# A change to a kernel

A Trainium2 kernel in Tile for eight cores. Each change is traced through the code before it is run; then its result is given, and at the end why.

## The inputs

From the reference program:

~~~python
kernel_name = 'mk_adj_resnorm_d2_adj_r2_e39ee8'
~~~

The reference program's inputs, by name, type and shape, before any split over the cores:

~~~text
x: bfloat16 [4096, 128]
adj: bfloat16 [4096, 4096]
L0_gnn_d_list: bfloat16 [3, 4096]
L0_gnn_weight: bfloat16 [128, 128]
L0_gnn_filt: bfloat16 [3, 4096]
L0_gnn_bias: bfloat16 [128]
L1_gnn_W_in: bfloat16 [128, 128]
L1_gnn_W_out: bfloat16 [128, 128]
~~~

## The kernel

This version passes the check below.

~~~python
import concourse.bass as bass
from concourse import mybir
from concourse.replica_groups import get_cc_xor_peer_info
from concourse.masks import make_identity
F32 = mybir.dt.float32
BF = mybir.dt.bfloat16
ACTF = mybir.ActivationFunctionType
ALU = mybir.AluOpType
AX = mybir.AxisListType
ET = mybir.EngineType
GROUPS = [list(range(8))]
EPS = 1e-5
def input_shard_spec():
    return {}
def kernel(tc, ins, outs):
    nc = tc.nc
    x, adj = ins["x"], ins["adj"]
    w0, wi, wo = ins["L0_gnn_weight"], ins["L1_gnn_W_in"], ins["L1_gnn_W_out"]
    dl, fl, bias = ins["L0_gnn_d_list"], ins["L0_gnn_filt"], ins["L0_gnn_bias"]
    out = outs[0]
    adj_own = adj.rearrange("(q c b a e) j -> c q b a e j", q=4, c=8, b=2, a=32, e=2)
    x_own = x.rearrange("(q c b a e) f -> c q a b (e f)", q=4, c=8, b=2, a=32, e=2)
    x_all = x.rearrange("(q w a e) f -> q a w (e f)", q=4, w=16, a=32, e=2)
    dl_own = dl.rearrange("r (q c s) -> c (r q) s", q=4, c=8)
    fl_own = fl.rearrange("r (q c s) -> c (r q) s", q=4, c=8)
    out_v = out.rearrange("(q c b a e) f -> b q a c (e f)", q=4, c=8, b=2, a=32, e=2)
    with (
        tc.sbuf_pool(name="sb", bufs=1) as sb,
        tc.sbuf_pool(name="tmp", bufs=3) as tmp,
        tc.psum_pool(name="ps", bufs=1) as ps,
    ):
        def bank(n, shape=(128, 512), dt=F32):
            return ps.tile(list(shape), dt, name=f"bank{n}", tag=f"bank{n}")
        L = [[sb.tile([128, 4, 512], BF, name=f"L{k}_{g}") for g in range(2)] for k in range(4)]
        fill = sb.tile([128, 512], BF, name="fill")
        AT = sb.tile([128, 16, 16, 32], F32, name="AT")
        AN = sb.tile([128, 4, 4096], BF, name="AN")
        X = sb.tile([128, 16, 258], BF, name="X")
        XO = sb.tile([128, 4, 128], BF, name="XO")
        Tm = [sb.tile([128, 128], BF, name=f"Tm{k}") for k in range(4)]
        Tall = [sb.tile([128, 8, 128], BF, name=f"Tall{k}") for k in range(4)]
        X1b = [sb.tile([128, 130], BF, name=f"X1b{k}") for k in range(4)]
        X1T = [sb.tile([128, 2, 128], BF, name=f"X1T{h}") for h in range(2)]
        Ym = [sb.tile([128, 2, 128], BF, name=f"Ym{h}") for h in range(2)]
        Yall = [sb.tile([128, 8, 2, 128], BF, name=f"Yall{h}") for h in range(2)]
        Qp = [sb.tile([128, 8, 130], BF, name=f"Qp{q}") for q in range(4)]
        Qall = [sb.tile([128, 8, 130], BF, name=f"Qall{q}") for q in range(4)]
        QT = sb.tile([128, 4, 4, 32], BF, name="QT")
        W0 = sb.tile([128, 128], BF, name="W0")
        WI = sb.tile([128, 128], BF, name="WI")
        WO = sb.tile([128, 128], BF, name="WO")
        BI = sb.tile([1, 128], BF, name="BI")
        ones1 = sb.tile([1, 128], BF, name="ones1")
        ones12 = sb.tile([12, 1], F32, name="ones12")
        ident = sb.tile([128, 128], BF, name="ident")
        D = sb.tile([12, 128], BF, name="D")
        FL = sb.tile([12, 128], BF, name="FL")
        V = sb.tile([12, 128], F32, name="V")
        V2 = sb.tile([12, 2, 2, 4, 32], F32, name="V2")
        M4 = sb.tile([12, 4], F32, name="M4")
        S = sb.tile([128, 4], F32, name="S")
        G = [sb.tile([128, 256], BF, name=f"G{h}") for h in range(2)]
        Z = [sb.tile([128, 128], F32, name=f"Z{k}") for k in range(4)]
        eps = sb.tile([128, 1], F32, name="eps")
        dmy = sb.tile([128, 1], F32, name="dmy")
        rdeg = sb.tile([128, 4], F32, name="rdeg")
        Fm = [sb.tile([128, 2, 128], BF, name=f"Fm{b}") for b in range(2)]
        Fall = [sb.tile([128, 8, 2, 128], BF, name=f"Fall{b}") for b in range(2)]
        Y = [sb.tile([128, 128], F32, name=f"Y{k}") for k in range(4)]
        ATb = AT[:].rearrange("p w k c -> p w (k c)").bitcast(BF).rearrange("p w (i e) -> p w e i", e=2)
        def recip_deg(dst, deg, n):
            z = tmp.tile([128, n], F32, name="z")
            g = tmp.tile([128, n], F32, name="g")
            nc.vector.tensor_scalar(out=z[:], in0=deg, scalar1=0.0, scalar2=None, op0=ALU.is_le)
            nc.vector.scalar_tensor_tensor(out=g[:], in0=deg, scalar=0.0, in1=z[:], op0=ALU.max, op1=ALU.add)
            nc.vector.reciprocal(out=dst, in_=g[:])
        def ln_stats(srcs):
            st = tmp.tile([128, 2, 6], F32, name="st")
            mv = tmp.tile([128, 2, 2], F32, name="mv")
            sd = tmp.tile([128, 2], F32, name="sd")
            for m in range(2):
                nc.vector.bn_stats(out=st[:, m, :], in_=srcs[m])
            for m in range(2):
                nc.vector.bn_aggr(out=mv[:, m, :], in_=st[:, m, :])
            nc.scalar.activation(out=sd[:], in_=mv[:, :, 1], func=ACTF.Sqrt, bias=eps[:])
            return mv, sd
        def ln_apply(srcs, dsts, mv, sd):
            rs = tmp.tile([128, 2], F32, name="rs")
            nm = tmp.tile([128, 1], F32, name="nm")
            nc.vector.reciprocal(out=rs[:], in_=sd[:])
            nc.vector.scalar_tensor_tensor(
                out=nm[:], in0=mv[:, 1, 0:1], scalar=-1.0, in1=rs[:, 1:2], op0=ALU.mult, op1=ALU.mult
            )
            nc.vector.tensor_scalar(
                out=dsts[0], in0=srcs[0], scalar1=mv[:, 0, 0:1], scalar2=rs[:, 0:1], op0=ALU.subtract, op1=ALU.mult
            )
            nc.scalar.activation(out=dsts[1], in_=srcs[1], func=ACTF.Identity, scale=rs[:, 1:2], bias=nm[:])
        for b in range(2):
            nc.gpsimd.memset(Fall[b][:], 0.0)
        with (
            tc.manual_schedule(engines={ET.PE, ET.DVE, ET.Activation, ET.SP, ET.Pool}),
            tc.collective(
                replica_groups=GROUPS,
                shared_outs=[t[:] for t in (*Tall, *Yall, *Qall, *Fall)],
                sems=14,
            ) as cc,
        ):
            sems = cc.sems
            n_sent = [0]
            def send(dst, src, **pattern):
                sem = sems[n_sent[0]]
                n_sent[0] += 1
                inc = cc.remote_dma_broadcast_einops(dst[:], src, remote_sem=sem, **pattern)
                cc.wait_inc(sem, inc, acquire=[dst[:]])
            nc.vector.memset(X[:, :, 0:1], 1.0)
            nc.vector.memset(X[:, :, 257:258], 1.0)
            nc.gpsimd.memset(fill[:], 0.0)
            def keep_warm(n, b):
                junk = bank(b)
                for _ in range(n):
                    nc.tensor.matmul(junk[:], lhsT=fill[:, 0:128], rhs=fill[:], start=True, stop=True)
            def to_rank0(arm, r):
                chip = arm.logical - arm.logical % 8
                return get_cc_xor_peer_info(chip + r, r, node_id_4=arm.node_id_4)
            def gather(dst, src):
                sem = sems[n_sent[0]]
                n_sent[0] += 1
                for arm in tc.SwitchCoreId([ET.Pool]):
                    me = arm.logical % 8
                    peer = to_rank0(arm, me)
                    cc.remote_dma(
                        dst[:, me],
                        src[:],
                        remote_sem=sem,
                        pid=peer.peer_pid,
                        routing_id=peer.peer_routing_id,
                        dma_engine_mask=peer.peer_dma_mask,
                    )
                    if me == 0:
                        inc = sum(to_rank0(arm, r).peer_dma_mask.bit_count() for r in range(8))
                        cc.wait_inc(sem, inc, acquire=[dst[:]])
            for q in range(3):
                nc.scalar.dma_start(out=X[32 * q : 32 * q + 32, :, 1:257], in_=x_all[q])
            pid_s = nc.sync.partition_id()
            nc.sync.dma_start(out=D[:], in_=dl_own[bass.ds(pid_s, 1)].rearrange("o r s -> (o r) s"))
            nc.sync.dma_start(out=FL[:], in_=fl_own[bass.ds(pid_s, 1)].rearrange("o r s -> (o r) s"))
            for k in range(4):
                for g in range(2):
                    for q in range(4):
                        j0 = 1024 * q + 512 * g
                        nc.sync.dma_start(
                            out=L[k][g][32 * q : 32 * q + 32, :, :],
                            in_=adj_own[bass.ds(pid_s, 1), :, k // 2, :, k % 2, j0 : j0 + 512].rearrange(
                                "o q a j -> a (o q) j"
                            ),
                        )
                if k == 0:
                    nc.sync.dma_start(out=X[96:128, :, 1:257], in_=x_all[3])
            def load_rows(h, b, q):
                nc.sync.dma_start(
                    out=AN[32 * q : 32 * q + 32, 2 * b : 2 * b + 2, 2048 * h : 2048 * h + 2048],
                    in_=adj_own[bass.ds(pid_s, 1), q, b, :, :, 2048 * h : 2048 * h + 2048].rearrange(
                        "o a e j -> (o a) e j"
                    ),
                )
            for q in range(3):
                load_rows(0, 0, q)
            make_identity(nc, ident[:])
            pid_g = nc.gpsimd.partition_id()
            for q in range(4):
                nc.gpsimd.dma_start(
                    out=XO[32 * q : 32 * q + 32, :, :].rearrange("p (b e) f -> p b (e f)", b=2),
                    in_=x_own[bass.ds(pid_g, 1), q].rearrange("o a b f -> (o a) b f"),
                )
            nc.gpsimd.dma_start(out=W0[:], in_=w0[:, :])
            nc.gpsimd.dma_start(out=BI[:], in_=bias[:].unsqueeze(0))
            nc.gpsimd.dma_start(out=WI[:], in_=wi[:, :])
            nc.gpsimd.dma_start(out=WO[:], in_=wo[:, :])
            nc.vector.memset(eps[:], EPS)
            nc.scalar.activation(out=dmy[:], in_=eps[:], func=ACTF.Sqrt, bias=eps[:])
            nc.vector.memset(ones1[:], 1.0)
            nc.vector.memset(ones12[:], 1.0)
            for k in range(4):
                nc.vector.memset(X1b[k][:, 128:130], 1.0)
            for q in range(4):
                nc.vector.memset(Qp[q][:, :, 129:130], 0.0)
            nc.vector.tensor_reduce(
                out=M4[:], in_=ident[0:12, 0:12].rearrange("p (r q) -> p q r", r=3), axis=AX.X, op=ALU.add
            )
            nc.vector.tensor_tensor(out=V[:], in0=D[:], in1=D[:], op=ALU.mult)
            nc.vector.tensor_tensor(out=V[:], in0=V[:], in1=FL[:], op=ALU.mult)
            for q in range(4):
                nc.vector.tensor_scalar(
                    out=V2[:, :, :, q, :],
                    in0=V[:].rearrange("p (b a e) -> p b e a", b=2, e=2),
                    scalar1=M4[:, q : q + 1],
                    scalar2=None,
                    op0=ALU.mult,
                )
            keep_warm(8, 4)
            sps = bank(2, (128, 4))
            for k in range(4):
                nc.tensor.matmul(
                    sps[:, k : k + 1],
                    lhsT=V2[:, k // 2, k % 2].rearrange("p q a -> p (q a)"),
                    rhs=ones12[:],
                    start=True,
                    stop=True,
                )
            nc.scalar.copy(out=S[:], in_=sps[:])
            keep_warm(6, 4)
            def row_degree(k, acc):
                dg = tmp.tile([128, 1], F32, name="dg")
                nc.vector.tensor_reduce(
                    out=dg[:],
                    in_=acc[:, 0:258].rearrange("p (t s) -> p s t", s=129)[:, 0, :],
                    axis=AX.X,
                    op=ALU.add,
                )
                recip_deg(rdeg[:, k : k + 1], dg[:], 1)
            ups = [None, None]
            n_mm = [0, 0]
            def pass2(k, lo, hi, cores=range(8)):
                h = lo // 256
                if ups[h] is None:
                    ups[h] = bank(2 + 2 * h, (128, 256))
                for c in cores:
                    nc.tensor.matmul(
                        ups[h][:, lo - 256 * h : hi - 256 * h],
                        lhsT=Tall[k][:, c, :],
                        rhs=ATb[:, 2 * c + k // 2, k % 2, lo:hi],
                        start=(n_mm[h] == 0),
                        stop=(k == 3 and c == 7),
                        skip_group_check=True,
                    )
                    n_mm[h] += 1
            def pass1(k, acc, w0, w1):
                for w in range(w0, w1):
                    for e in range(2):
                        nc.tensor.matmul(
                            acc[:, e : e + 129],
                            lhsT=ATb[:, w, e, 128 * k : 128 * k + 128],
                            rhs=X[:, w, 129 * e : 129 * e + 129],
                            skip_group_check=True,
                            start=(w == 0 and e == 0),
                            stop=(w == 15 and e == 1),
                        )
            acc = None
            zps = [bank(n, (128, 128)) for n in (3, 5, 6, 7)]
            for k in range(4):
                for wq in range(4):
                    nc.vector.transpose(
                        out=AT[:, 4 * wq : 4 * wq + 4, 4 * k : 4 * k + 4, :].rearrange("p w k c -> p k w c"),
                        in_=L[k][wq // 2][:, :, 256 * (wq % 2) : 256 * (wq % 2) + 256]
                        .bitcast(F32)
                        .rearrange("p q (w a) -> p q w a", a=32),
                    )
                if k:
                    row_degree(k - 1, acc)
                acc = bank(k % 2)
                pass1(k, acc, 0, 8)
                if k == 2:
                    pass2(0, 0, 256)
                elif k == 3:
                    pass2(1, 256, 384)
                pass1(k, acc, 8, 16)
                if k == 0:
                    for m in range(4):
                        nc.tensor.matmul(zps[m][:], lhsT=ident[:], rhs=XO[:, m, :], start=True, stop=False)
                        nc.tensor.matmul(zps[m][:], lhsT=ones1[:], rhs=BI[:], start=False, stop=False)
                    keep_warm(3, 4)
                elif k == 1:
                    keep_warm(2, 4)
                elif k == 2:
                    pass2(0, 256, 384)
                    pass2(1, 0, 256)
                nc.scalar.activation(out=Tm[k][:], in_=acc[:, 1:129], func=ACTF.Copy, scale=S[:, k : k + 1])
                send(Tall[k], Tm[k][:], repeat="R p f -> S p R f")
            nc.scalar.copy(out=AN[96:128, 0, 0:1], in_=Tm[3][96:128, 0:1])
            load_rows(0, 0, 3)
            for q in range(4):
                load_rows(0, 1, q)
            for b in range(2):
                for q in range(4):
                    load_rows(1, b, q)
            row_degree(3, acc)
            pass2(0, 384, 512)
            pass2(1, 384, 512)
            pass2(2, 0, 256)
            pass2(2, 256, 512)
            pass2(3, 0, 256)
            def add_update(h):
                nc.scalar.copy(out=G[h][:], in_=ups[h][:])
                for m in range(2):
                    nc.tensor.matmul(
                        zps[2 * h + m][:], lhsT=G[h][:, 128 * m : 128 * m + 128], rhs=W0[:], start=False, stop=True
                    )
            zs = [[zps[2 * h + m][:] for m in range(2)] for h in range(2)]
            x1s = [[X1b[2 * h + m][:, 0:128] for m in range(2)] for h in range(2)]
            pass2(3, 256, 512, range(5))
            add_update(0)
            pass2(3, 256, 512, range(5, 8))
            st = ln_stats(zs[0])
            add_update(1)
            ln_apply(zs[0], x1s[0], *st)
            def p3out(units, ks):
                for k in ks:
                    for q, c0, t in units:
                        for c in range(c0, min(c0 + 3, 8)):
                            nc.tensor.matmul(
                                t[:, c - c0, :],
                                lhsT=AN[:, k, 1024 * q + 128 * c : 1024 * q + 128 * c + 128],
                                rhs=X1b[k][:, 0:129],
                                start=(k == 0 and c == c0),
                                stop=(k == 3),
                                skip_group_check=True,
                            )
            def p3out_units(q):
                return [
                    (q, c0, bank(n, (128, 3, 129)))
                    for c0, n in zip((0, 3, 6), ((0, 1, 2), (5, 4, 6), (0, 1, 2), (3, 7, 5))[q])
                ]
            def p3out_send(units):
                for q, c0, t in units:
                    n = min(3, 8 - c0)
                    if c0 == 3:
                        nc.vector.tensor_copy(out=Qp[q][:, c0 : c0 + n, 0:129], in_=t[:, 0:n, :])
                    else:
                        nc.scalar.copy(out=Qp[q][:, c0 : c0 + n, 0:129], in_=t[:, 0:n, :])
                send(Qall[q], Qp[q][:], rearrange="R p S f -> S p R f")
            def y_transpose(h):
                tp = bank(3 + 4 * h, (128, 2, 128), BF)
                for m in range(2):
                    nc.tensor.transpose(tp[:, m, :], X1b[2 * h + m][:, 0:128], ident[:])
                if h:
                    nc.vector.tensor_copy(out=X1T[h][:], in_=tp[:])
                else:
                    nc.scalar.copy(out=X1T[h][:], in_=tp[:])
            def y_send(h):
                yp = bank(3 + 4 * h, (128, 2, 128))
                for m in range(2):
                    nc.tensor.matmul(yp[:, m, :], lhsT=X1T[h][:, m, :], rhs=WI[:], start=True, stop=True)
                if h:
                    nc.vector.tensor_copy(out=Ym[h][:], in_=yp[:])
                else:
                    nc.scalar.copy(out=Ym[h][:], in_=yp[:])
                send(Yall[h], Ym[h][:], repeat="R p k f -> S p R k f")
            y_transpose(0)
            ln_apply(zs[1], x1s[1], *ln_stats(zs[1]))
            u0 = p3out_units(0)
            p3out(u0, (0, 1))
            y_send(0)
            u1 = p3out_units(1)
            p3out(u1[:1], (0, 1))
            y_transpose(1)
            p3out(u0, (2, 3))
            p3out_send(u0)
            y_send(1)
            p3out(u1[:1], (2, 3))
            p3out(u1[1:], range(4))
            p3out_send(u1)
            u2 = p3out_units(2)
            p3out(u2, range(4))
            p3out_send(u2)
            qs = sb.tile([128, 4, 129], F32, name="qs")
            qn = sb.tile([128, 4, 128], BF, name="qn")
            def qsum(q):
                nc.vector.tensor_reduce(
                    out=qs[:, q, :], in_=Qall[q][:, :, 0:129].rearrange("p r f -> p f r"), axis=AX.X, op=ALU.add
                )
            def qscale(q0):
                rc = tmp.tile([128, 2], F32, name="rc")
                recip_deg(rc[:], qs[:, q0 : q0 + 2, 128], 2)
                for q in (q0, q0 + 1):
                    nc.vector.tensor_scalar(
                        out=qn[:, q, :], in0=qs[:, q, 0:128], scalar1=rc[:, q - q0 : q - q0 + 1], scalar2=None, op0=ALU.mult
                    )
            qsum(0)
            u3 = p3out_units(3)
            p3out(u3, range(4))
            p3out_send(u3)
            accs = {}
            def p3in(k, lo=0, hi=4):
                if lo == 0:
                    accs[k] = bank((4, 6, 0, 1)[k], (128, 128))
                acc = accs[k]
                n = 8 * lo
                for k2 in range(lo, hi):
                    for c in range(8):
                        nc.tensor.matmul(
                            acc[:],
                            lhsT=ATb[:, 2 * c + k2 // 2, k2 % 2, 128 * k : 128 * k + 128],
                            rhs=Yall[k2 // 2][:, c, k2 % 2, :],
                            start=(n == 0),
                            stop=(n == 31),
                        )
                        n += 1
                if hi < 4:
                    return
                nc.scalar.activation(out=Z[k][:], in_=acc[:], func=ACTF.Copy, scale=rdeg[:, k : k + 1])
            def qtrans(q):
                tq = bank((2, 3, 7, 2)[q], (128, 128), BF)
                nc.tensor.transpose(tq[:], qn[:, q, :], ident[:])
                nc.scalar.copy(
                    out=QT[:, :, q, :].rearrange("f (b e) a -> f b e a", b=2),
                    in_=tq[:].rearrange("f (b a e) -> f b e a", b=2, e=2),
                )
            def tail_sum(h):
                op = bank((5, 3)[h], (128, 2, 128))
                for m in range(2):
                    nc.tensor.matmul(
                        op[:, m, :],
                        lhsT=ident[:],
                        rhs=X1b[2 * h + m][:, 0:128],
                        start=(m == 0),
                        stop=False,
                        skip_group_check=True,
                    )
                for m in range(2):
                    nc.tensor.matmul(
                        op[:, m, :],
                        lhsT=QT[:, 2 * h + m].rearrange("f q a -> f (q a)"),
                        rhs=WO[:],
                        start=False,
                        stop=True,
                        skip_group_check=True,
                    )
                for m in range(2):
                    k = 2 * h + m
                    nc.vector.tensor_tensor(out=Y[k][:], in0=Z[k][:], in1=op[:, m, :], op=ALU.add)
                return [Y[2 * h + m][:] for m in range(2)]
            def tail_out(h, ys, stats):
                ln_apply(ys, [Fm[h][:, m, :] for m in range(2)], *stats)
                gather(Fall[h], Fm[h])
            qsum(1)
            qscale(0)
            qsum(2)
            qsum(3)
            qscale(2)
            p3in(0)
            p3in(1)
            p3in(2)
            qtrans(0)
            p3in(3, 0, 2)
            for q in range(1, 4):
                qtrans(q)
            ys0 = tail_sum(0)
            st0 = ln_stats(ys0)
            p3in(3, 2, 4)
            tail_out(0, ys0, st0)
            ys1 = tail_sum(1)
            tail_out(1, ys1, ln_stats(ys1))
            for h in range(2):
                for q in range(4):
                    (nc.scalar if h and q % 2 else nc.sync).dma_start(
                        out=out_v[h, q], in_=Fall[h][32 * q : 32 * q + 32, :, :, :].rearrange("p c e f -> p c (e f)")
                    )
~~~

## The check

Each version is built for the chip and then run in the instruction-level simulator with its race detector on. The run must end, and the outputs must be finite and agree with the reference within bounds. A version can fail by a data race, a semaphore race, a deadlock, NaN or inf, wrong values, a read of memory that it has not written, or a refusal by the build. The simulator fills memory that was never written with NaN and refuses most reads of bytes that still belong to an earlier tile. Tile gives a tile its slot at its first write; tiles of one tag take their slots in the order in which the code first writes them, while other ready work may be reordered; a deadlock over slots is found when the kernel is built.

## Change 1, to the kernel above

~~~diff
--- before.py
+++ after.py
@@ -1,3 +1,4 @@
+from contextlib import ExitStack
 import concourse.bass as bass
 from concourse import mybir
 from concourse.replica_groups import get_cc_xor_peer_info
@@ -60,7 +61,6 @@
         M4 = sb.tile([12, 4], F32, name="M4")
         S = sb.tile([128, 4], F32, name="S")
         G = [sb.tile([128, 256], BF, name=f"G{h}") for h in range(2)]
-        Z = [sb.tile([128, 128], F32, name=f"Z{k}") for k in range(4)]
         eps = sb.tile([128, 1], F32, name="eps")
         dmy = sb.tile([128, 1], F32, name="dmy")
         rdeg = sb.tile([128, 4], F32, name="rdeg")
@@ -95,16 +95,25 @@
                 out=dsts[0], in0=srcs[0], scalar1=mv[:, 0, 0:1], scalar2=rs[:, 0:1], op0=ALU.subtract, op1=ALU.mult
             )
             nc.scalar.activation(out=dsts[1], in_=srcs[1], func=ACTF.Identity, scale=rs[:, 1:2], bias=nm[:])
-        for b in range(2):
-            nc.gpsimd.memset(Fall[b][:], 0.0)
-        with (
-            tc.manual_schedule(engines={ET.PE, ET.DVE, ET.Activation, ET.SP, ET.Pool}),
-            tc.collective(
-                replica_groups=GROUPS,
-                shared_outs=[t[:] for t in (*Tall, *Yall, *Qall, *Fall)],
-                sems=14,
-            ) as cc,
-        ):
+        with ExitStack() as stack:
+            stack.enter_context(
+                tc.manual_schedule(engines={ET.PE, ET.DVE, ET.Activation, ET.SP, ET.Pool})
+            )
+            nc.vector.memset(X[:, :, 0:1], 1.0)
+            nc.vector.memset(X[:, :, 257:258], 1.0)
+            nc.vector.memset(eps[:], EPS)
+            for q in range(3):
+                nc.scalar.dma_start(out=X[32 * q : 32 * q + 32, :, 1:257], in_=x_all[q])
+            nc.gpsimd.memset(fill[:], 0.0)
+            for b in range(2):
+                nc.vector.memset(Fall[b][:], 0.0)
+            cc = stack.enter_context(
+                tc.collective(
+                    replica_groups=GROUPS,
+                    shared_outs=[t[:] for t in (*Tall, *Yall, *Qall, *Fall)],
+                    sems=14,
+                )
+            )
             sems = cc.sems
             n_sent = [0]
             def send(dst, src, **pattern):
@@ -112,9 +121,6 @@
                 n_sent[0] += 1
                 inc = cc.remote_dma_broadcast_einops(dst[:], src, remote_sem=sem, **pattern)
                 cc.wait_inc(sem, inc, acquire=[dst[:]])
-            nc.vector.memset(X[:, :, 0:1], 1.0)
-            nc.vector.memset(X[:, :, 257:258], 1.0)
-            nc.gpsimd.memset(fill[:], 0.0)
             def keep_warm(n, b):
                 junk = bank(b)
                 for _ in range(n):
@@ -139,23 +145,27 @@
                     if me == 0:
                         inc = sum(to_rank0(arm, r).peer_dma_mask.bit_count() for r in range(8))
                         cc.wait_inc(sem, inc, acquire=[dst[:]])
-            for q in range(3):
-                nc.scalar.dma_start(out=X[32 * q : 32 * q + 32, :, 1:257], in_=x_all[q])
             pid_s = nc.sync.partition_id()
             nc.sync.dma_start(out=D[:], in_=dl_own[bass.ds(pid_s, 1)].rearrange("o r s -> (o r) s"))
             nc.sync.dma_start(out=FL[:], in_=fl_own[bass.ds(pid_s, 1)].rearrange("o r s -> (o r) s"))
-            for k in range(4):
+            pid_a = nc.scalar.partition_id()
+            def load_cols(k, g):
+                eng, pid = (nc.scalar, pid_a) if g and k < 3 else (nc.sync, pid_s)
+                for q in range(4):
+                    j0 = 1024 * q + 512 * g
+                    eng.dma_start(
+                        out=L[k][g][32 * q : 32 * q + 32, :, :],
+                        in_=adj_own[bass.ds(pid, 1), :, k // 2, :, k % 2, j0 : j0 + 512].rearrange(
+                            "o q a j -> a (o q) j"
+                        ),
+                    )
+            load_cols(0, 0)
+            load_cols(0, 1)
+            nc.sync.dma_start(out=X[96:128, :, 1:257], in_=x_all[3])
+            nc.scalar.activation(out=dmy[:], in_=eps[:], func=ACTF.Sqrt, bias=eps[:])
+            for k in (1, 2, 3):
                 for g in range(2):
-                    for q in range(4):
-                        j0 = 1024 * q + 512 * g
-                        nc.sync.dma_start(
-                            out=L[k][g][32 * q : 32 * q + 32, :, :],
-                            in_=adj_own[bass.ds(pid_s, 1), :, k // 2, :, k % 2, j0 : j0 + 512].rearrange(
-                                "o q a j -> a (o q) j"
-                            ),
-                        )
-                if k == 0:
-                    nc.sync.dma_start(out=X[96:128, :, 1:257], in_=x_all[3])
+                    load_cols(k, g)
             def load_rows(h, b, q):
                 nc.sync.dma_start(
                     out=AN[32 * q : 32 * q + 32, 2 * b : 2 * b + 2, 2048 * h : 2048 * h + 2048],
@@ -163,7 +173,7 @@
                         "o a e j -> (o a) e j"
                     ),
                 )
-            for q in range(3):
+            for q in range(4):
                 load_rows(0, 0, q)
             make_identity(nc, ident[:])
             pid_g = nc.gpsimd.partition_id()
@@ -176,8 +186,6 @@
             nc.gpsimd.dma_start(out=BI[:], in_=bias[:].unsqueeze(0))
             nc.gpsimd.dma_start(out=WI[:], in_=wi[:, :])
             nc.gpsimd.dma_start(out=WO[:], in_=wo[:, :])
-            nc.vector.memset(eps[:], EPS)
-            nc.scalar.activation(out=dmy[:], in_=eps[:], func=ACTF.Sqrt, bias=eps[:])
             nc.vector.memset(ones1[:], 1.0)
             nc.vector.memset(ones12[:], 1.0)
             for k in range(4):
@@ -262,7 +270,7 @@
                 if k == 2:
                     pass2(0, 0, 256)
                 elif k == 3:
-                    pass2(1, 256, 384)
+                    pass2(1, 0, 128)
                 pass1(k, acc, 8, 16)
                 if k == 0:
                     for m in range(4):
@@ -273,19 +281,18 @@
                     keep_warm(2, 4)
                 elif k == 2:
                     pass2(0, 256, 384)
-                    pass2(1, 0, 256)
                 nc.scalar.activation(out=Tm[k][:], in_=acc[:, 1:129], func=ACTF.Copy, scale=S[:, k : k + 1])
                 send(Tall[k], Tm[k][:], repeat="R p f -> S p R f")
-            nc.scalar.copy(out=AN[96:128, 0, 0:1], in_=Tm[3][96:128, 0:1])
-            load_rows(0, 0, 3)
+            nc.scalar.copy(out=AN[0:32, 2, 0:1], in_=Tm[3][0:32, 0:1])
             for q in range(4):
                 load_rows(0, 1, q)
             for b in range(2):
                 for q in range(4):
                     load_rows(1, b, q)
             row_degree(3, acc)
+            pass2(1, 128, 256)
             pass2(0, 384, 512)
-            pass2(1, 384, 512)
+            pass2(1, 256, 512)
             pass2(2, 0, 256)
             pass2(2, 256, 512)
             pass2(3, 0, 256)
@@ -395,9 +402,6 @@
                             stop=(n == 31),
                         )
                         n += 1
-                if hi < 4:
-                    return
-                nc.scalar.activation(out=Z[k][:], in_=acc[:], func=ACTF.Copy, scale=rdeg[:, k : k + 1])
             def qtrans(q):
                 tq = bank((2, 3, 7, 2)[q], (128, 128), BF)
                 nc.tensor.transpose(tq[:], qn[:, q, :], ident[:])
@@ -405,33 +409,54 @@
                     out=QT[:, :, q, :].rearrange("f (b e) a -> f b e a", b=2),
                     in_=tq[:].rearrange("f (b a e) -> f b e a", b=2, e=2),
                 )
-            def tail_sum(h):
-                op = bank((5, 3)[h], (128, 2, 128))
-                for m in range(2):
+            op = bank(5, (128, 4, 128))
+            Y1 = sb.tile([128, 4, 128], F32, name="keep")
+            def tail_keep():
+                for k in range(4):
                     nc.tensor.matmul(
-                        op[:, m, :],
+                        op[:, k, :],
                         lhsT=ident[:],
-                        rhs=X1b[2 * h + m][:, 0:128],
-                        start=(m == 0),
+                        rhs=X1b[k][:, 0:128],
+                        start=(k == 0),
                         stop=False,
                         skip_group_check=True,
                     )
-                for m in range(2):
+            def tail_sum():
+                for k in range(4):
                     nc.tensor.matmul(
-                        op[:, m, :],
-                        lhsT=QT[:, 2 * h + m].rearrange("f q a -> f (q a)"),
+                        op[:, k, :],
+                        lhsT=QT[:, k].rearrange("f q a -> f (q a)"),
                         rhs=WO[:],
                         start=False,
                         stop=True,
                         skip_group_check=True,
                     )
-                for m in range(2):
-                    k = 2 * h + m
-                    nc.vector.tensor_tensor(out=Y[k][:], in0=Z[k][:], in1=op[:, m, :], op=ALU.add)
-                return [Y[2 * h + m][:] for m in range(2)]
-            def tail_out(h, ys, stats):
-                ln_apply(ys, [Fm[h][:, m, :] for m in range(2)], *stats)
-                gather(Fall[h], Fm[h])
+                nc.scalar.copy(out=Y1[:], in_=op[:])
+            def tail_ln(ks):
+                n = len(ks)
+                st = tmp.tile([128, n, 6], F32, name=f"tst{n}")
+                mv = tmp.tile([128, n, 2], F32, name=f"tmv{n}")
+                sd = tmp.tile([128, n], F32, name=f"tsd{n}")
+                rs = tmp.tile([128, n], F32, name=f"trs{n}")
+                for k in ks:
+                    nc.vector.scalar_tensor_tensor(
+                        out=Y[k][:], in0=accs[k][:], scalar=rdeg[:, k : k + 1], in1=Y1[:, k, :], op0=ALU.mult, op1=ALU.add
+                    )
+                for m, k in enumerate(ks):
+                    nc.vector.bn_stats(out=st[:, m, :], in_=Y[k][:])
+                for m in range(n):
+                    nc.vector.bn_aggr(out=mv[:, m, :], in_=st[:, m, :])
+                nc.scalar.activation(out=sd[:], in_=mv[:, :, 1], func=ACTF.Sqrt, bias=eps[:])
+                nc.vector.reciprocal(out=rs[:], in_=sd[:])
+                for m, k in enumerate(ks):
+                    nc.vector.tensor_scalar(
+                        out=Fm[k // 2][:, k % 2, :],
+                        in0=Y[k][:],
+                        scalar1=mv[:, m, 0:1],
+                        scalar2=rs[:, m : m + 1],
+                        op0=ALU.subtract,
+                        op1=ALU.mult,
+                    )
             qsum(1)
             qscale(0)
             qsum(2)
@@ -439,17 +464,17 @@
             qscale(2)
             p3in(0)
             p3in(1)
+            tail_keep()
             p3in(2)
-            qtrans(0)
+            for q in range(4):
+                qtrans(q)
             p3in(3, 0, 2)
-            for q in range(1, 4):
-                qtrans(q)
-            ys0 = tail_sum(0)
-            st0 = ln_stats(ys0)
+            tail_sum()
             p3in(3, 2, 4)
-            tail_out(0, ys0, st0)
-            ys1 = tail_sum(1)
-            tail_out(1, ys1, ln_stats(ys1))
+            tail_ln((0, 1, 2))
+            gather(Fall[0], Fm[0])
+            tail_ln((3,))
+            gather(Fall[1], Fm[1])
             for h in range(2):
                 for q in range(4):
                     (nc.scalar if h and q % 2 else nc.sync).dma_start(
~~~

### Trace

1. The diff, hunk by hunk.
- Import of `ExitStack`.
- `Z` (four [128,128] F32 tiles) is removed.
- The `with` becomes an `ExitStack`. `manual_schedule` is entered first, then the memsets of `X` edges, `eps`, `fill` and `Fall` and three `X` loads, then `tc.collective`. The `Fall` memset moves from Pool to DVE.
- `load_cols(k, g)` sends L[k][1], k<3, to the ACT queue with `pid_a`. The dummy Sqrt moves behind the first ACT loads.
- `load_rows(0, 0, 3)` is issued early. The gating copy moves to `AN[0:32, 2, 0:1]`.
- `pass2` for rows k=0 and k=1 is re-split over banks 2 and 4.
- `p3in` loses its evacuation to `Z`. `op` becomes one 2 KiB tile in bank 5, with `Y1` ("keep") as its SBUF copy. `tail_keep`, `tail_sum` and `tail_ln` replace the old tail, with new tmp tags `tst`, `tmv`, `tsd`, `trs` for n=3 and n=1.
- The final order of PE, DVE and ACT work changes.

2. Entry and exit. Could the contexts close in a wrong order? `ExitStack` leaves in reverse, the collective before the manual schedule, as the nested `with` did. All later code remains inside the block. `cc` is bound by `enter_context` before `sems = cc.sems`. Closed.

3. `Fall`. Who orders the DVE memset of `Fall` against peers' writes into rank 0? `nc.vector.memset(Fall[b][:], 0.0)` precedes `tc.collective(... shared_outs=[... *Fall])` in program order, so the entry names a tile with one earlier writer, as the base did with the Pool writer. What the entry emits is not printed. There is also a data path: memset is early in DVE's queue, and rank 0's own `Tm`, `Qp` and LayerNorm work follow it. A peer reaches `gather` only after `Qall` data from rank 0, whose c0 == 3 part is copied by rank 0's DVE after that memset in the strict FIFO queue. Other cores need the zeros only for their local output DMA, a tracked read of the same tile. Closed on the printed lines by `shared_outs`, with the entry's emission as a residue.

4. `X` and `eps`. The edge memsets write columns 0 and 257, and the DMAs write 1:257: disjoint elements. Rows 0:96 come from ACT, and 96:128 from SP by `x_all[3]`. `eps` is written by DVE before `nc.scalar.activation(out=dmy[:], in_=eps[:]...)`. `fill` is written by Pool before `keep_warm`. Every first read has a writer.

5. L loads. For k=0: g=0 goes to SP and g=1 to ACT. k=2: the same. k=3: `g and k < 3` is false for g=1, so both go to SP. All eight tiles receive q=0..3, so 32 DMAs, the same number as before. `pid_a = nc.scalar.partition_id()` belongs to the engine that uses it in `bass.ds(pid, 1)`. A plain load on ACT is hardware-generated, according to the Trainium skill's page "DMA: Bandwidth & Descriptors". Each DMA has 32×4 runs of 1 KiB, far from the descriptor limit. Two queues finish in any order, but `nc.vector.transpose` reads L[k][wq // 2] tile by tile, a tracked read. Does an ACT load block ACT? The L tiles have no earlier accessor, so no wait on their data holds it. Closed.

6. `AN`. Which write gates the late loads now? `nc.scalar.copy(out=AN[0:32, 2, 0:1], in_=Tm[3][0:32, 0:1])`, then `load_rows(0, 1, 0)` writes AN[0:32, 2:4, 0:2048], which overlaps it, so the DMA follows the copy. The junk element is overwritten. Early loads fill planes 0:2 for all four q, late ones planes 2:4 and the upper half. Rows 96:128 of planes 0:2 are now loaded in the early loop, so nothing is missing.

7. `pass2` coverage. Bank 2, columns 0:256. Row 0 whole at k=2; row 1 in 0:128 at k=3 and 128:256 after the loop; rows 2 and 3 whole. Bank 4, columns 256:512. Row 0 in 256:384 at k=2 and 384:512 after; row 1 256:512; rows 2 and 3 whole. Each row covers each column once.

8. `pass2` flags. Bank 4: the first matmul, `pass2(0, 256, 384)` c=0, has start because `n_mm[1] == 0`, clearing the bank and setting columns 0:128. Later `pass2(0, 384, 512)` c=0 finds bits clear in 128:256 and overwrites; c=1..7 add. Then `pass2(1, 256, 512)` adds on all 256 columns. Were this order reversed, it would still give a sum. Bank 2 starts with full width, and `pass2(1, 0, 128)` adds. The page "PSUM — Partial Sum Buffer" gives exactly this add-or-overwrite rule. Are the ATb columns present? `pass2(1, 0, 128)` at k=3 reads i in 0..127, transposed at k=0; `Tall[1]` was sent at the end of k=1. `pass2(0, 256, 384)` needs the k=2 transpose, already issued. Closed.

9. Slots of the tail. `op = bank(5, (128, 4, 128))` is 4×128×4 = 2048 B, one bank. Earlier bank 5 tiles in write order: zps[1], u1's c0=0 unit, u3's c0=6 unit. The last is evacuated by ACT in `p3out_send(u3)`, before `tail_keep`. The four accumulators hold 4, 6, 0 and 1 until `tail_ln`; qtrans uses 2, 3, 7, 2. Does anyone want an accumulator's bank again? No later `bank` call names 0, 1, 4 or 6. qtrans(3) waits for qtrans(0)'s ACT copy, and no ACT instruction in between waits on qtrans(3). No cycle.

10. Accumulation in `op`. k=0 starts and clears the whole bank. k=1..3 write disjoint columns 128:256, 256:384, 384:512 with clear bits, so they overwrite. `tail_sum` then adds QT·WO into four column ranges with bits set. PE matmuls in between go to banks 0, 2, 3, 7 and 1. `nc.scalar.copy(out=Y1[:], in_=op[:])` reads all eight results after their writes. QT is complete since all four `qtrans` precede `tail_sum`.

11. `tail_ln` operands. `scalar_tensor_tensor` reads `accs[k][:]` from PSUM and `Y1[:, k, :]` from SBUF, with `rdeg` a pointer scalar in SBUF: one PSUM tensor, within the PSUM page's limit. The result acc·rdeg + (X1 + QT·WO) equals the old Z + op. For n=3 the shapes are [128,3,6], [128,3,2], [128,3]; for n=1, `mv[:, :, 1]` is [128,1], matching `sd`. `Fm[k // 2][:, k % 2, :]` gives Fm[0] both halves and Fm[1][:, 0] in the first call, Fm[1][:, 1] in the second. `gather(Fall[0], Fm[0])` follows the first, `gather(Fall[1], Fm[1])` the second.

12. Split accumulation. `p3in(3, 0, 2)` ends at n=16; `p3in(3, 2, 4)` resumes at n=8·2=16 with no start, and stops at 31. DVE reads bank 4, 6 and 0 while PE may write bank 1: different banks. `tail_ln((3,))` waits for the last matmul into `accs[3]`.

13. Counts and names. Semaphores: 4 Tall, 2 Yall, 4 Qall, 2 Fall = 12 of 14, unchanged. `Z` has no remaining reader. SBUF loses 2 KiB and gains 2 KiB plus small tmp tiles, so growth is small.

14. Weighing. No certain fault was met. The riskiest new access is the DVE memset of `Fall` inside the manual schedule, ordered before remote writes by `shared_outs=[... *Fall]` and by the Qall data path. Next is the shared `op` bank, closed by `start=(k == 0)` over disjoint columns. The forecast is a pass.

Verdict before the run: it passes the check (chance of passing: 84 in 100).

### Result

The version passed the check.

## Why change 1 passed

A near version deadlocked:

~~~text
concourse.bass_interp.DeadlockException: Deadlock detected!
Tile Y1_166 (needed by I-978, InstTensorScalarPtr from kernel.py::442) is waiting for a slot of tag 'Y1' (without tag= or offset=, a tile's tag is its name) of pool 'sb' (bufs=1); all of that tag's slots are held by Y1_800.
If the tiles on a line above must be live at the same time, raise bufs= for their tag or give some of them another tag.
Core 0, ins I-979, InstTensorScalarPtr from kernel.py::442 deadlocked waiting for instruction I-978, InstTensorScalarPtr from kernel.py::442 to start in instruction I-979
[cut]
~~~

From that version to this one:

~~~diff
--- before.py
+++ after.py
@@ -411,5 +411,5 @@
                 )
             op = bank(5, (128, 4, 128))
-            Y1 = sb.tile([128, 4, 128], F32, name="Y1")
+            Y1 = sb.tile([128, 4, 128], F32, name="keep")
             def tail_keep():
                 for k in range(4):
~~~

The easiest place to break was the name of the new copy. `Y = [sb.tile([128, 128], F32, name=f"Y{k}") for k in range(4)]` already gives pool `sb` (bufs=1) a tile with the tag `Y1`. The passing version allocates `Y1 = sb.tile([128, 4, 128], F32, name="keep")`, so the copy has a tag and a slot of its own.

The near version wrote `name="Y1"`. Its message states the rule: without `tag=` or `offset=`, a tile's tag is its name. It reports that `Y1_166`, needed by I-978, waits for the one slot, which `Y1_800` holds. From the code, `Y1_800` is the copy filled by `nc.scalar.copy(out=Y1[:], in_=op[:])`, and I-978 is likely the k=1 `scalar_tensor_tensor`, which writes `Y[1]` and reads `Y1[:, 1, :]`. The slot cannot be freed before its own reader I-978, nor before the k=2 and k=3 readers, so the wait is circular. I-979, queued behind, is only where the stall shows.

Where `name=` is given, Python variable names do not matter: the variable is `Y1` in both versions. The kernel before the change had only `Y[1]` under that tag. The full [128, 4, 128] `op` is one 2 KiB bank, and `start=(k == 0)` with disjoint columns keeps its sums.

On a chip. No chip run of this version is shown, and a pass in the simulator leaves that open.

The trace in hindsight. No step decided the real risk: step 13 headed its check "Counts and names" but looked only at `Z` for names and never compared `name="keep"` with the `Y{k}` tags. Steps 7 to 12 close the arithmetic, banks and accumulation correctly on recount.

Step 1 is false where it says "`pass2` for rows k=0 and k=1 is re-split": row 0 keeps 0:256, 256:384 and 384:512, and only row 1 changes, from 0:256, 256:384, 384:512 to 0:128, 128:256, 256:512.

Step 3 rested partly on the unprinted emission of the collective's entry. The result settles, for the simulator only, that the DVE memset of `Fall` raised no reported race.

To carry over. When a new tile is added to a bufs=1 pool, compare its name, as a tag, with every generated name such as `Y{k}`, and look for an instruction that reads the one and writes the other.
